# A change to a kernel

A Trainium2 kernel in raw Bass. Each change is traced through the code before it is run; then its result is given, and at the end why.

## The inputs

The reference program's inputs, by name, type and shape:

~~~text
x: float32 [8, 256, 256]
ctx_512: float32 [8, 64, 64]
L0_attn_weight: float32 [2, 256]
L0_attn_bias: float32 [256]
L0_attn_decay_value: float32 [2, 1]
L0_xattn_Wq: float32 [256, 256]
L0_xattn_Wkv_expand: float32 [512, 64]
L0_xattn_Wout: float32 [256, 256]
L0_ffn_router_w: float32 [256, 8]
L0_ffn_gate_w: float32 [8, 256, 256]
L0_ffn_up_w: float32 [8, 256, 256]
L0_ffn_down_w: float32 [8, 256, 256]
L0_ffn_shared_gate_w: float32 [256, 256]
L0_ffn_shared_up_w: float32 [256, 256]
L0_ffn_shared_down_w: float32 [256, 256]
L1_attn_W_q: float32 [256, 256]
L1_attn_W_kv: float32 [256, 256]
L1_attn_W_o: float32 [256, 256]
L1_xattn_Wq: float32 [2048, 256]
L1_xattn_w_kc_q: float32 [16, 128, 192]
L1_xattn_w_kc_kv: float32 [16, 128, 64]
L1_xattn_W_qr: float32 [16, 192, 64]
L1_xattn_W_kr: float32 [16, 64, 64]
L1_xattn_Wo: float32 [256, 2048]
L1_ffn_w_gate_up: float32 [2048, 256]
L1_ffn_w_proj: float32 [256, 1024]
~~~

## The kernel

This version passes the check below. Parts that the changes do not touch are left out, as marked.

~~~python
import concourse.bass as bass
from concourse import mybir
from contextlib import ExitStack
import numpy as np
F32, F16, BF16, I32 = mybir.dt.float32, mybir.dt.float16, mybir.dt.bfloat16, mybir.dt.int32
ALU = mybir.AluOpType
ACT = mybir.ActivationFunctionType
AX = mybir.AxisListType
P = 128
NB, S, D = 8, 256, 256
T = S // P
C = D // P
L, DC = 64, 64
NH = 16
HD = D // NH
NP = NH // 2
NE = 8
KQ, DCQ, R = 128, 192, 64
# ... lines 19 to 24 stand in the diff
PARTS = 4
ETILES = 8
NT = -(-(NTOK // P + NE - 1) // ETILES) * ETILES
VW = 2 * HD + 2
# ... lines 29 to 85 left out
class Engine:
    def __init__(self, queue, sem):
        self.q, self.sem, self.count, self.seen = queue, sem, 0, {}
    def done(self, inst):
        inst.then_inc(self.sem, 1)
        self.count += 1
        return (self.sem, self.count)
    def wait(self, *tokens):
        for token in tokens:
            if token is None:
                continue
            if isinstance(token, list):
                self.wait(*token)
                continue
            sem, value = token
            if self.seen.get(id(sem), 0) < value:
                self.q.wait_ge(sem, value)
                self.seen[id(sem)] = value
class Dma:
    def __init__(self, sem):
        self.sem, self.count = sem, 0
    def start(self, queue, out, in_):
        queue.dma_start(out, in_).then_inc(self.sem, 16)
        self.count += 16
# ... lines 110 to 129 stand in the diff
        sems = []
        def sem(name):
            s = ctx.enter_context(nc.semaphore(name))
            sems.append(s)
# ... lines 134 to 138 left out
        pe, act, dve, pool, sp = (Engine(q, sem("s_" + n)) for n, q in (
# ... lines 140 to 142 left out
        def dma_group(name):
            d = Dma(sem(name))
# ... lines 145 to 152 left out
        banks = [Bank(ctx.enter_context(nc.psum_tensor(f"bank{i}", [P, 512], F32))) for i in range(8)]
        ring = Ring(pe, banks)
        def meet():
            for d in dmas:
                if d.count:
                    sp.wait((d.sem, d.count))
# ... lines 159 to 161 left out
            for e in engines:
                e.count, e.seen = 0, {}
# ... lines 164 to 170 stand in the diff
            ap, dt, shape = K[name]
# ... lines 172 to 182 left out
        w_fgu = sb("w_fgu", [P, C, 2 * FH], BF16)
# ... lines 184 to 206 left out
        def split(ps, pair_, after, also=None):
            hi, lo = pair_
            act.wait(after, also)
            th = act.done(nc.scalar.activation(hi, ps, ACT.Copy))
            dve.wait(after, also, th)
            tl = dve.done(nc.vector.tensor_tensor(lo, ps, hi, ALU.subtract))
            return [th, tl]
# ... lines 214 to 219 left out
        def transposes(blocks, after, dt=F32):
            b = ring.take()
            pe.wait(after)
            view = b.t[:, :] if dt == F32 else b.t[:, :].bitcast(dt)
            for (c0, m, src) in blocks:
                n = src.shape[0]
                last = nc.tensor.transpose(view[0:m, c0:c0 + n], src, (ident if dt == F32 else ident_bf)[0:n, 0:n])
            return b, view, pe.done(last)
        with ExitStack() as pre:
# ... lines 229 to 237 left out
            wrow = sb("wrow", [P, S], F32, pre)
            wcol = sb("wcol", [P, C], F32, pre)
            dv = sb("dv", [P, 2], F32, pre)
            ones32 = sb("ones32", [P, P], F32, pre)
            power = [sb(f"power{n}", [P, 2, C], F32, pre) for n in range(2)]
            diag = [sb(f"diag{n}", [P, C, P], F32, pre) for n in range(2)]
            pw = [sb(f"pw{n}", [P, C, S], F32, pre) for n in range(2)]
# ... lines 245 to 289 left out
                    last = nc.tensor.matmul(b.t[:, n * S + c * P:n * S + (c + 1) * P], ones32[:], diag[n][:, c, :], start=True, stop=True)
# ... lines 291 to 301 stand in the diff
            t = dve.done(nc.vector.tensor_tensor(pw[0][:], pw[0][:], dmask[:], ALU.mult))
            split(pw[0][:], cut(w_mix, slice(None)), t)
            split(raw_r[:], cut(w_router, slice(None)), t_w)
            split(raw_sg[:], cut(w_sgu, slice(None)), t_w)
# ... lines 306 to 347 left out
        def layernorm(U, y_ready):
# ... lines 349 to 360 left out
            for t in range(T):
# ... lines 362 to 370 stand in the diff
            for t in range(T):
                for c in range(chunks):
                    last = mm3(o[:, t * D:(t + 1) * D], cut(lhs, slice(None), c, slice(t * P, (t + 1) * P)),
                               cut(w, slice(None), c, slice(None)), c == 0, c == chunks - 1)
            return pe.done(last)
        def add_to(U, dest, ps, a, after, scale=1.0):
            dve.wait(after)
            return dve.done(nc.vector.scalar_tensor_tensor(dest, ps[:, :].rearrange("p (t n) -> p t n", t=T), scale, a,
                                                           ALU.mult, ALU.add))
        def layer0(U, B, i):
            u = U.u
            tl = U.load.start(nc.sync, U.x[:], A["x"][bass.ds(i * UNITS + u, 1), :, :].rearrange("a (t p) n -> p (a t) n", p=P))
            for half in range(2):
# ... lines 384 to 405 stand in the diff
                k_ready = pool.done(nc.gpsimd.tensor_tensor(
                    B.kBD[part][:, :, :, :],
                    B.kT[part][:, :].rearrange("p (m k) -> p m k", m=C).unsqueeze(2).broadcast_to([P, C, 8, L]),
# ... lines 409 to 414 left out
            for j in range(2):
                v_ready = dve.done(nc.vector.scalar_tensor_tensor(B.vBD[1][:, :, j * HD:(j + 1) * HD], vp[:, :, j, :], kc["half_rows"][:, j:j + 1],
                                                                  B.vBD[0][:, :, j * HD:(j + 1) * HD], ALU.mult, ALU.subtract))
# ... lines 418 to 425 stand in the diff
                for c in range(C):
                    last = mm3(b.t[:, m * S:(m + 1) * S], cut(w_q0, slice(None), c, slice(m * P, (m + 1) * P)),
# ... lines 428 to 456 stand in the diff
                        o = b.t[:, n * S:(n + 1) * S]
                        kp = tuple(x[:, m, 2 * (p % 4):2 * (p % 4) + 2, :].rearrange("p a k -> p (a k)") for x in B.kBD)
                        nc.tensor.matmul(o, kp[0], B.qT[0][:, m, :], start=True, stop=False)
                        nc.tensor.matmul(o, kp[0], B.qT[1][:, m, :], start=False, stop=False)
# ... lines 461 to 481 stand in the diff
                        for t in range(T):
                            at = (t * 4 + p % 4) * VW
                            cols = slice(n * S + t * P, n * S + (t + 1) * P)
                            nc.tensor.matmul(bo.t[:, at:at + VW], B.ph[r][:, cols], B.vBD[0][:, p, :], start=True, stop=False)
# ... lines 486 to 513 stand in the diff
                for c in range(C):
# ... lines 515 to 520 stand in the diff
            wide = [P, T, NE]
# ... lines 522 to 528 left out
            hot = small(lambda: nc.vector.tensor_tensor(B.hot[:], kc["expert_m8"][:], B.first[:].unsqueeze(2).broadcast_to(wide), ALU.is_equal), tok)
# ... lines 530 to 535 stand in the diff
                o = b.t[:, t * NE:(t + 1) * NE]
# ... lines 537 to 553 left out
                                             B.xs[:, t, :], None).then_inc(s_scatter, 16)
# ... lines 555 to 560 stand in the diff
                        last = mm3(bb.t[:, k * S:(k + 1) * S], cut(w_sgu, slice(None), c, slice(base + m * P, base + (m + 1) * P)),
# ... lines 562 to 579 stand in the diff
            dve.wait(t)
            t = dve.done(nc.vector.tensor_tensor(dest, tmp, up, ALU.mult))
            bank.free = t
            return t
        def prepare(W, i):
# ... lines 585 to 591 left out
            for e in range(ne):
# ... lines 593 to 598 left out
                used = split(W.ed[:, e, :, :].rearrange("p c n -> p (c n)"), (edh, edl), t_e)
                yield
            sp.wait(used)
            nh = NH // PARTS
            hs = bass.ds(i * nh, nh)
            for o, src in ((W.cq, A["L1_xattn_w_kc_q"][hs, :, :].rearrange("h k q -> k h q")),
# ... lines 605 to 609 left out
                           (W.qr[:, 0, :, :], A["L1_xattn_W_qr"][hs, 0:96, :].rearrange("h q r -> q h r")),
                           (W.qr[:, 1, :, :], A["L1_xattn_W_qr"][hs, 96:192, :].rearrange("h q r -> q h r"))):
# ... lines 612 to 636 stand in the diff
                    nc.tensor.matmul(b.t[:, c * DC:(c + 1) * DC], W.t2[:, c * P:(c + 1) * P], W.t2[:, D:D + DC], start=True, stop=True)
                half = slice((j % 2) * DC, (j % 2 + 1) * DC)
                pe.wait(t3)
# ... lines 640 to 645 stand in the diff
                yield
            sp.wait(t3, f1, f2)
            for o, src in ((W.raw[:, 0:1024].rearrange("p (j n) -> p j n", j=4),
# ... lines 649 to 678 left out
            t = pool.done(nc.gpsimd.tensor_tensor(W.qb, W.qa, W.w16, ALU.subtract))
# ... lines 680 to 690 stand in the diff
        def prepare_all(W, i):
            for k in range(PARTS // TURNS):
                yield from prepare(W, i * (PARTS // TURNS) + k)
        class Box:
            pass
        def interleave(gens, lag=0):
            gens, rounds = list(gens), 0
            left = set(range(len(gens)))
            while left:
                for n in sorted(left):
                    if rounds >= n * lag:
                        try:
                            next(gens[n])
                        except StopIteration:
                            left.remove(n)
                rounds += 1
        with ExitStack() as scope:
            units, boxes = [], []
            for u in range(UNITS):
# ... lines 710 to 724 left out
                pf = sb(f"pf{u}", [P, 512], F32, scope)
# ... lines 726 to 760 left out
            with nc.Fori(0, TURNS) as i:
                seen_ready = [None, None]
# ... lines 763 to 769 stand in the diff
# ... lines 770 to 836 left out
        def expert_tile(X, i, n):
            row = nc.sync.value_load(tile_rows[0:1, bass.ds(i * ETILES + n, 1)], min_val=0, max_val=NE * REGION - P)
# ... lines 839 to 844 stand in the diff
            pe.wait(xT)
            gu = tuple(w[:, bass.ds(e_pe, 1), :].rearrange("p a n -> p (a n)") for w in w_egu)
            dn = tuple(w[:, bass.ds(e_pe, 1), :].rearrange("p a n -> p (a n)") for w in w_ed)
# ... lines 848 to 856 stand in the diff
            pe.wait(hT)
# ... lines 858 to 863 stand in the diff
# ... lines 864 to 876 left out
        def rsqrt(x, y, tmp, after):
# ... lines 878 to 882 left out
            dve.wait(after)
# ... lines 884 to 890 left out
        def layer1(U, B, i):
# ... lines 892 to 910 left out
            t = pool.done(nc.gpsimd.tensor_tensor(B.kv[:], B.kv[:], B.rot[:], ALU.add))
            pool.wait(t)
            for j in range(2):
# ... lines 914 to 951 stand in the diff
                o = b.t[:, t * D:(t + 1) * D]
                for s in range(t + 1):
                    m = kc["up_to"] if s == t else kc["all_ones"]
# ... lines 955 to 960 stand in the diff
            d4 = B.direct.rearrange("p t (a n) -> p t a n", a=2)
            x4 = B.cross.rearrange("p t (a n) -> p t a n", a=2)
            dve.done(nc.vector.tensor_tensor(B.direct, B.qc, b.t[:, :].rearrange("p (t n) -> p t n", t=T), ALU.mult))
# ... lines 964 to 967 left out
            v4 = B.qc.rearrange("p t (a n) -> p t a n", a=2)
            n0 = NH
            pool.done(nc.gpsimd.tensor_tensor(v4[:, :, 0, n0:], d4[:, :, 0, n0:], d4[:, :, 1, n0:], ALU.subtract))
# ... lines 971 to 988 stand in the diff
                    p = 2 * g + n
# ... lines 990 to 1061 stand in the diff
                    pe.wait(outs[p // 2])
                    last = mm3(b.t[:, t * D:(t + 1) * D], tuple(x[:, p // 2, (p % 2) * S + t * P:(p % 2) * S + (t + 1) * P] for x in B.oT),
                               cut(w_lo, slice(None), p, slice(None)), p == 0, p == NP - 1)
# ... lines 1065 to 1105 stand in the diff
                    pe.wait(hs[m])
                    for part in range(2):
                        last = nc.tensor.matmul(b.t[:, t * D:(t + 1) * D], B.hT[part][:, m, t * P:(t + 1) * P], w_fp[:, m, :],
                                                start=(m == 0 and part == 0), stop=(m == FH // P - 1 and part == 1))
            y_mm = pe.done(last)
            bs = ring.take()
            pe.wait(sqs)
# ... lines 1113 to 1118 stand in the diff
            tok = pool.done(nc.gpsimd.tensor_tensor(B.inv[:], B.inv[:], minus_half[:, 0:T], ALU.pow))
# ... lines 1120 to 1129 left out
        with ExitStack() as scope:
            units, boxes = [], []
# ... lines 1132 to 1135 left out
            for u in range(UNITS):
# ... lines 1137 to 1152 left out
                def part(first, words, dt=F32):
                    a = area[:, first:first + words]
# ... lines 1155 to 1160 stand in the diff
                B.vT = tuple(part(3072 + 256 * k, 256, F16).rearrange(tn, t=C) for k in range(2))
                B.oT = B.qT = tuple(part(1024 * k, 1024, F16).rearrange("p (g n) -> p g n", g=NP // 2) for k in range(2))
                B.hT = tuple(part(1024 * k, 1024, F16).rearrange("p (m n) -> p m n", n=S) for k in range(2))
                B.ph, B.pl = ([part(2048 + 256 * (2 * k + r), 256, F16) for r in range(2)] for k in range(2))
                B.pf = [part(3072, 512)] * 2
                B.of = part(3584, 512).rearrange("p (n t e) -> p n t e", n=2, t=T)
                B.hf, B.s1, B.sg = part(2048, 512), part(2560, 512), part(3072, 512)
                units.append(U)
# ... lines 1169 to 1175 stand in the diff
        "L0_ffn_shared_up_w", "L0_ffn_shared_down_w", "L1_attn_W_q", "L1_attn_W_kv", "L1_attn_W_o", "L1_xattn_Wq",
# ... lines 1177 to 1198 left out
~~~

## The check

Each version is built for the chip and then run in the instruction-level simulator with its race detector on. The run must end, and the outputs must be finite and agree with the reference within bounds. A version can fail by a data race, a semaphore race, a deadlock, NaN or inf, wrong values, a read of memory that it has not written, or a refusal by the build. The simulator fills memory that was never written with NaN and refuses most reads of bytes that still belong to an earlier tile.

## Change 1, to the kernel above

~~~diff
--- before.py
+++ after.py
@@ -19,6 +19,7 @@
 FH = 1024
 GRP = 64
 NTOK = NB * S
+LAG0, LAG1 = 3, 3
 REGION = NTOK
 UNITS = 4
 TURNS = NB // UNITS
@@ -110,20 +111,28 @@
         return (self.sem, self.count)
 class Bank:
     def __init__(self, tensor):
-        self.t, self.free, self.held = tensor, None, False
+        self.t, self.after, self.taken = tensor, None, False
+    @property
+    def free(self):
+        return self.after
+    @free.setter
+    def free(self, tokens):
+        self.after, self.taken = tokens, False
 class Ring:
     def __init__(self, pe, banks):
         self.pe, self.banks, self.at = pe, banks, 0
-    def take(self, hold=False):
-        while True:
+    def room(self, n):
+        while sum(not b.taken for b in self.banks) < n:
+            yield
+    def take(self):
+        for _ in self.banks:
             b = self.banks[self.at % len(self.banks)]
             self.at += 1
-            if not b.held:
-                break
-        b.held = hold
-        self.pe.wait(b.free)
-        b.free = None
-        return b
+            if not b.taken:
+                self.pe.wait(b.after)
+                b.after, b.taken = None, True
+                return b
+        raise AssertionError("no free bank")
 def build(nc, A, K, out):
     ctx = ExitStack()
     with ctx:
@@ -164,7 +173,7 @@
             for d in dmas:
                 d.count = 0
             for b in banks:
-                b.free = None
+                b.after, b.taken = None, False
         kc = {}
         late = ("dft", "dft_back", "decay_steps", "decay_mask", "tile_no", "expert_no", "region_edges", "rope_cos", "rope_sin")
         def load_table(name, group, scope=None):
@@ -291,11 +300,11 @@
             t = pe.done(last)
             dve.wait(t)
             dve.done(nc.vector.tensor_tensor(wcol[:], wcol[:], power[0][:, 1, :], ALU.mult))
-            t = b.free = dve.done(nc.vector.tensor_tensor(wrow[:], wrow[:], b.t[:, S:2 * S], ALU.mult))
+            t = dve.done(nc.vector.tensor_tensor(wrow[:], wrow[:], b.t[:, S:2 * S], ALU.mult))
             dve.wait(t)
             for c in range(C):
-                dve.done(nc.vector.tensor_scalar(pw[0][:, c, :], b.t[:, 0:S], wcol[:, c:c + 1], None, ALU.mult))
-                b.free = dve.done(nc.vector.tensor_scalar(pw[1][:, c, :], wrow[:], power[1][:, 1, c:c + 1], None, ALU.mult))
+                t = b.free = dve.done(nc.vector.tensor_scalar(pw[0][:, c, :], b.t[:, 0:S], wcol[:, c:c + 1], None, ALU.mult))
+                t = dve.done(nc.vector.tensor_scalar(pw[1][:, c, :], wrow[:], power[1][:, 1, c:c + 1], None, ALU.mult))
             dve.wait((dve.sem, dve.count))
             t = dve.done(nc.vector.tensor_tensor(pw[0][:], pw[0][:], pw[1][:], ALU.add))
             dve.wait(t)
@@ -362,9 +371,12 @@
                 tok = dve.done(nc.vector.tensor_scalar(U.x[:, t, :], U.y[:, t, :], U.mv[:, t, 0:1], U.rstd[:, t:t + 1],
                                                        ALU.subtract, ALU.mult))
             U.x_ready = tok
+            yield
         def turn_x(U):
+            yield from ring.room(1)
             b, v, t = transposes([(c * S + s * P, P, U.x[:, s, c * P:(c + 1) * P])
                                           for c in range(C) for s in range(T)], U.x_ready)
+            yield
             U.xT_ready = b.free = split(v[:, :].rearrange("p (c n) -> p c n", c=C), cut(U.xT, slice(None)), t, U.xT_read)
         def project(U, lhs, w, chunks, o, ready):
             pe.wait(ready)
@@ -384,22 +396,28 @@
                 tl = U.load.start(nc.sync, B.ctx[half * L:(half + 1) * L, :],
                                   A["ctx_512"][bass.ds(i * UNITS + u, 1), :, :].rearrange("a l n -> (a l) n"))
             U.x_ready = tl
-            turn_x(U)
+            yield from turn_x(U)
+            yield from ring.room(1)
             b, v, t = transposes([(0, DC, B.ctx[:, :])], tl)
+            yield
             ctxT_ready = b.free = split(v[0:DC, 0:P], cut(B.ctxT, slice(None)), t)
             yield
             pool.wait(tl)
             xb = pool.done(nc.gpsimd.tensor_tensor(U.y[:], U.x[:], bias_row[:].unsqueeze(1).broadcast_to([P, T, D]), ALU.add))
+            yield from ring.room(1)
             b = ring.take()
             mixed = project(U, U.xT, w_mix, C, b.t, U.xT_ready)
             U.xT_read = mixed
+            yield
             y_ready = b.free = add_to(U, U.y[:], b.t, U.y[:], [mixed, xb])
+            yield from ring.room(1)
             b = ring.take()
             pe.wait(ctxT_ready)
             for m in range(C):
                 mm3(b.t[:, m * L:(m + 1) * L], cut(w_kv0, slice(None), slice(m * P, (m + 1) * P)),
                     cut(B.ctxT, slice(None), slice(0, L)), True, True)
             t = pe.done(mm3(b.t[:, D:2 * D], cut(B.ctxT, slice(None), slice(None)), cut(w_kv0, slice(None), slice(D, 2 * D)), True, True))
+            yield
             kv_read = split(b.t[:, 0:C * L], cut(B.kT, slice(None)), t)
             pool.wait(kv_read)
             for part in range(2):
@@ -418,8 +436,9 @@
             b.free = [kv_read, vh, v_ready]
             yield
             yield from layernorm(U, y_ready)
-            turn_x(U)
-            yield
+            yield from turn_x(U)
+            yield
+            yield from ring.room(1)
             b = ring.take()
             pe.wait(U.xT_ready)
             for m in range(C):
@@ -428,29 +447,35 @@
                                cut(U.xT, slice(None), c, slice(None)), c == 0, c == C - 1)
             t = pe.done(last)
             U.xT_read = t
+            yield
             q_ready = b.free = split(b.t[:, :].rearrange("p (m n) -> p m n", m=C), cut(B.qT, slice(None)), t)
             yield
-            pe.wait(q_ready, k_ready)
             for t in range(T):
                 for m in range(C):
+                    yield from ring.room(1)
+                    pe.wait(q_ready, k_ready)
                     b = ring.take()
                     last = nc.tensor.matmul(b.t[:, :], B.qT[0][:, m, t * P:(t + 1) * P],
                                             B.kBD[0][:, m, :, :].rearrange("p a k -> p (a k)"), start=True, stop=(t > 0))
                     if t == 0:
                         last = nc.tensor.matmul(b.t[:, :], ident_bf[:], kc["causal_rows"][:], start=False, stop=True)
                     tok = pe.done(last)
+                    yield
                     dve.wait(tok)
                     mx = b.free = dve.done(nc.vector.tensor_reduce(B.mx[:, t, m * 8:(m + 1) * 8],
                                                                    b.t[:, :].rearrange("p (h k) -> p h k", k=L), AX.X, ALU.max))
-                yield
+            yield
+            yield from ring.room(1)
             b, v, t = transposes([(t * P, NH, B.mx[:, t, :]) for t in range(T)], mx)
+            yield
             act.wait(t)
             mT = b.free = act.done(nc.scalar.activation(B.mT[:, :], v[0:NH, 0:S], ACT.Copy))
             yield
-            pe.wait(mT, v_ready)
             p_done, pf_read = {}, None
             for g in range(NP // 2 + 1):
+                yield from ring.room(2)
                 if g < NP // 2:
+                    pe.wait(mT, v_ready)
                     b = ring.take()
                     for n in range(2):
                         p, m = 2 * g + n, (2 * g + n) // 4
@@ -461,21 +486,11 @@
                         nc.tensor.matmul(o, kp[1], B.qT[0][:, m, :], start=False, stop=False)
                         nc.tensor.matmul(b.t[:, n * S:n * S + L], ident_bf[:], kc["causal_cols"][:], start=False, stop=False)
                         last = nc.tensor.matmul(o, kc["minus_head"][:, p, :], B.mT[:, :], start=False, stop=True)
-                    tok = pe.done(last)
-                    r = g % 2
-                    act.wait(tok, p_done.get(g - 2), pf_read)
-                    th = act.done(nc.scalar.activation(B.ph[r][:, :], b.t[:, :], ACT.Exp, scale=0.25))
-                    tf = act.done(nc.scalar.activation(B.pf[r][:, :], b.t[:, :], ACT.Exp, scale=0.25))
-                    b.free = tf
-                    dve.wait(tf, p_done.get(g - 2))
-                    tlow = dve.done(nc.vector.tensor_tensor(B.pl[r][:, :], B.pf[r][:, :], B.ph[r][:, :], ALU.subtract))
-                    pf_read = tlow
-                    parts = [th, tlow]
-                    yield
+                    scored = pe.done(last)
                 if g > 0:
                     r, k = (g - 1) % 2, (g - 1) // 2
                     if g % 2 == 1:
-                        bo = ring.take(hold=True)
+                        bo = ring.take()
                     pe.wait(prev)
                     for n in range(2):
                         p = 2 * (g - 1) + n
@@ -486,28 +501,41 @@
                             nc.tensor.matmul(bo.t[:, at:at + 2 * HD], B.ph[r][:, cols], B.vBD[1][:, p, :], start=False, stop=False)
                             last = nc.tensor.matmul(bo.t[:, at:at + VW], B.pl[r][:, cols], B.vBD[0][:, p, :], start=False, stop=True)
                     p_done[g - 1] = pe.done(last)
-                    if g % 2 == 0:
-                        both = bo.t[:, 0:8 * VW].rearrange("p (g w) -> p g w", w=VW)
-                        dve.wait(p_done[g - 1])
-                        tok = dve.done(nc.vector.reciprocal(B.rden[:], both[:, :, 2 * HD:VW]))
-                        dve.wait(tok)
-                        tok = bo.free = dve.done(nc.vector.tensor_tensor(
-                            B.of[:, k, :].rearrange("p (g j e) -> p g j e", g=8, j=2),
-                            both[:, :, 0:2 * HD].rearrange("p g (j e) -> p g j e", j=2),
-                            B.rden[:].unsqueeze(3).broadcast_to([P, 8, 2, HD]), ALU.mult))
-                        bo.held = False
+                yield
                 if g < NP // 2:
-                    prev = parts
+                    r = g % 2
+                    act.wait(scored, p_done.get(g - 2), pf_read)
+                    th = act.done(nc.scalar.activation(B.ph[r][:, :], b.t[:, :], ACT.Exp, scale=0.25))
+                    tf = b.free = act.done(nc.scalar.activation(B.pf[r][:, :], b.t[:, :], ACT.Exp, scale=0.25))
+                if g > 0 and g % 2 == 0:
+                    both = bo.t[:, 0:8 * VW].rearrange("p (g w) -> p g w", w=VW)
+                    dve.wait(p_done[g - 1])
+                    tok = dve.done(nc.vector.reciprocal(B.rden[:], both[:, :, 2 * HD:VW]))
+                    dve.wait(tok)
+                    tok = bo.free = dve.done(nc.vector.tensor_tensor(
+                        B.of[:, k, :].rearrange("p (g j e) -> p g j e", g=8, j=2),
+                        both[:, :, 0:2 * HD].rearrange("p g (j e) -> p g j e", j=2),
+                        B.rden[:].unsqueeze(3).broadcast_to([P, 8, 2, HD]), ALU.mult))
+                if g < NP // 2:
+                    dve.wait(tf, p_done.get(g - 2))
+                    pf_read = dve.done(nc.vector.tensor_tensor(B.pl[r][:, :], B.pf[r][:, :], B.ph[r][:, :], ALU.subtract))
+                    prev = [th, pf_read]
+                yield
+            yield from ring.room(1)
             b, v, t = transposes([(c * S + s * P, P, B.of[:, c, s * P:(s + 1) * P]) for c in range(C) for s in range(T)], tok)
+            yield
             o_ready = b.free = split(v[:, :].rearrange("p (c n) -> p c n", c=C), cut(B.oT, slice(None)), t)
             yield
+            yield from ring.room(1)
             b = ring.take()
             t = project(U, B.oT, w_o0, C, b.t, o_ready)
+            yield
             y_ready = b.free = add_to(U, U.y[:], b.t, U.x[:], t)
             yield
             yield from layernorm(U, y_ready)
-            turn_x(U)
-            yield
+            yield from turn_x(U)
+            yield
+            yield from ring.room(1)
             b = ring.take()
             pe.wait(U.xT_ready)
             for t in range(T):
@@ -515,6 +543,7 @@
                     last = mm3(b.t[:, t * NE:(t + 1) * NE], cut(U.xT, slice(None), c, slice(t * P, (t + 1) * P)),
                                cut(w_router, slice(None), c, slice(None)), c == 0, c == C - 1)
             tok = pe.done(last)
+            yield
             def small(make, *after):
                 dve.wait(*after)
                 return dve.done(make())
@@ -530,6 +559,7 @@
             gate = small(lambda: nc.vector.tensor_scalar(B.score[:], B.score[:], 0.5, 0.5, ALU.mult, ALU.add), gate)
             gate = small(lambda: nc.vector.tensor_tensor(B.xs, U.x[:], B.score[:].unsqueeze(2).broadcast_to([P, T, D]), ALU.mult), gate)
             yield
+            yield from ring.room(1)
             b = ring.take()
             pe.wait(hot, B.seen_ready[0])
             for t in range(T):
@@ -555,6 +585,7 @@
             yield
             hidden = []
             for m in range(C):
+                yield from ring.room(1)
                 bb = ring.take()
                 for k, base in ((0, 0), (1, D)):
                     for c in range(C):
@@ -562,18 +593,21 @@
                                    cut(U.xT, slice(None), c, slice(None)), c == 0, c == C - 1)
                 tok = pe.done(last)
                 U.xT_read = tok
-                h = swiglu(bb, bb.t[:, 0:S], bb.t[:, S:2 * S], B.sg[:, 0:S], B.hf[:, m * S:(m + 1) * S], tok, None)
+                yield
+                h = swiglu(bb, bb.t[:, 0:S], bb.t[:, S:2 * S], B.sg[:, 0:S], B.hf[:, m * S:(m + 1) * S], tok, hidden[-1] if hidden else None)
                 hidden.append(h)
                 yield
             h_ready = split(B.hf.rearrange("p (m n) -> p m n", m=C), cut(B.oT, slice(None)), hidden)
             yield
+            yield from ring.room(1)
             b = ring.take()
             t = project(U, B.oT, w_sd, C, b.t, h_ready)
+            yield
             t = b.free = add_to(U, U.y[:], b.t, U.x[:], t, 0.5)
             sp.wait(t)
             d_out.start(nc.sync, x_mid[bass.ds(i * UNITS + u, 1), :, :].rearrange("a (t p) n -> p (a t) n", p=P), U.y[:])
         def swiglu(bank, gate, up, tmp, dest, after, tmp_free):
-            act.wait(after, (dve.sem, dve.count) if dve.count else None)
+            act.wait(after, tmp_free)
             t = act.done(nc.scalar.activation(tmp, gate, ACT.Tanh, scale=0.5))
             dve.wait(t)
             t = dve.done(nc.vector.scalar_tensor_tensor(tmp, tmp, 1.0, gate, ALU.add, ALU.mult))
@@ -612,25 +646,34 @@
                 t_l = d_prep.start(nc.sync, o, src)
             yield
             for j in range(nh):
+                yield from ring.room(1)
                 b = ring.take()
                 pe.wait(t_l)
                 for q in range(2):
                     last = nc.tensor.matmul(b.t[0:96, q * D:(q + 1) * D], W.cq[:, j, q * 96:(q + 1) * 96], W.wq[:, j, :], start=True, stop=True)
                 t = pe.done(last)
+                yield
                 act.wait(t)
                 t1 = b.free = act.done(nc.scalar.activation(W.t1[:], b.t[0:96, :].rearrange("p (q n) -> p q n", q=2), ACT.Copy))
+                yield
+                yield from ring.room(1)
                 b = ring.take()
                 nc.tensor.transpose(b.t[0:R, D:D + DC], W.kr[:, j, :], ident[0:DC, 0:DC])
                 pe.wait(t1)
                 for q in range(2):
                     last = nc.tensor.matmul(b.t[0:R, 0:D], W.qr[:, q, j, :], W.t1[:, q, :], start=(q == 0), stop=(q == 1))
                 t = pe.done(last)
+                yield
                 act.wait(t)
                 t2 = b.free = act.done(nc.scalar.activation(W.t2[:], b.t[0:R, 0:D + DC], ACT.Copy))
                 yield
+                yield from ring.room(1)
                 b, v, t = transposes([(o * P, P, W.wo[:, o, j * KQ:(j + 1) * KQ]) for o in range(C)], None)
+                yield
                 act.wait(t)
                 t3 = b.free = act.done(nc.scalar.activation(W.t3[:], v[:, 0:D], ACT.Copy))
+                yield
+                yield from ring.room(1)
                 b = ring.take()
                 pe.wait(t2)
                 for c in range(C):
@@ -640,6 +683,7 @@
                 t = pe.done(nc.tensor.matmul(b.t[half, D:2 * D], W.ckv[:, j, :], W.t3[:], start=True, stop=True))
                 lq = tuple(x[:, :, bass.ds((i * nh + j) * DC, DC)] for x in w_lq)
                 lo = tuple(x[half, bass.ds(i * nh // 2 + j // 2, 1), :].rearrange("p a n -> p (a n)") for x in w_lo)
+                yield
                 f1 = split(b.t[:, 0:C * DC].rearrange("p (c n) -> p c n", c=C), lq, t)
                 f2 = split(b.t[half, D:2 * D], lo, t, f1)
                 b.free = f2
@@ -680,11 +724,15 @@
             pool.wait(t)
             t = pool.done(nc.gpsimd.tensor_tensor(W.qa, W.w16, W.qb, ALU.add))
             yield
+            yield from ring.room(1)
             b, v, t4 = transposes([(c * 512 + j * P, P, W.qa[:, j * D + c * P:j * D + (c + 1) * P]) for c in range(C) for j in range(4)], t, BF16)
+            yield
             act.wait(t4)
             b.free = act.done(nc.scalar.activation(w_fgu[:, :, bass.ds(i * 512, 512)], v[:, :].rearrange("p (c n) -> p c n", c=C), ACT.Copy))
+            yield from ring.room(1)
             b, v, t4 = transposes([(f * D + o * P, P, W.qa[:, 1024 + o * 256 + f * P:1024 + o * 256 + (f + 1) * P])
                                          for f in range(2) for o in range(C)], t, BF16)
+            yield
             act.wait(t4)
             W.free = [t, t4]
             b.free = act.done(nc.scalar.activation(w_fp[:, bass.ds(i * 2, 2), :], v[:, 0:512].rearrange("p (c n) -> p c n", c=2), ACT.Copy))
@@ -763,7 +811,7 @@
                 W.free = None
                 for U, B in zip(units, boxes):
                     B.seen_ready = seen_ready
-                interleave([layer0(U, B, i) for U, B in zip(units, boxes)] + [prepare_all(W, i)])
+                interleave([prepare_all(W, i)] + [layer0(U, B, i) for U, B in zip(units, boxes)], LAG0)
                 nc.sync.wait_ge(s_scatter, (i + 1) * (16 * T * UNITS))
                 meet()
         with ExitStack() as scope:
@@ -839,6 +887,7 @@
             e_pe = nc.tensor.value_load(tile_exp[0:1, bass.ds(i * ETILES + n, 1)], min_val=0, max_val=NE - 1)
             tl = X.load.start(nc.sync, X.x[:], sent[bass.ds(row, P), :])
             b, v, t = transposes([(c * P, P, X.x[:, c * P:(c + 1) * P]) for c in range(C)], tl)
+            yield
             xT = b.free = split(v[:, 0:D], cut(X.xT, slice(None)), t)
             yield
             b = ring.take()
@@ -848,9 +897,11 @@
             for c in range(C):
                 last = mm3(b.t[:, :], cut(X.xT, slice(None), slice(c * P, (c + 1) * P)), tuple(w[:, c * 2 * D:(c + 1) * 2 * D] for w in gu), c == 0, c == C - 1)
             t = pe.done(last)
+            yield
             h = swiglu(b, b.t[:, 0:D], b.t[:, D:2 * D], X.tmp[:], X.h[:], t, None)
             yield
             b, v, t = transposes([(c * P, P, X.h[:, c * P:(c + 1) * P]) for c in range(C)], h)
+            yield
             hT = b.free = split(v[:, 0:D], cut(X.hT, slice(None)), t)
             yield
             b = ring.take()
@@ -858,6 +909,7 @@
             for c in range(C):
                 last = mm3(b.t[:, 0:D], cut(X.hT, slice(None), slice(c * P, (c + 1) * P)), tuple(w[:, c * D:(c + 1) * D] for w in dn), c == 0, c == C - 1)
             t = pe.done(last)
+            yield
             act.wait(t)
             t = b.free = act.done(nc.scalar.activation(X.x[:], b.t[:, 0:D], ACT.Copy, scale=0.5))
             sp.wait(t)
@@ -914,38 +966,38 @@
                 t = pool.done(nc.gpsimd.tensor_scalar(B.kv2[:, j * DC:(j + 1) * DC], B.kv[:], kc["half_rows"][:, j:j + 1], None, ALU.mult))
             yield
             kv_ready = split(B.kv2[:], (B.kvd[0][:, 0:P], B.kvd[1][:]), t)
+            yield from ring.room(1)
             b, v, t = transposes([(0, P, B.kv2[:, :])], t)
+            yield
             kvT_ready = b.free = split(v[:, 0:P], cut(B.kvT, slice(None)), t)
             yield from layernorm(U, y_ready)
-            turn_x(U)
-            yield
-            sq_free = None
-            coef = []
-            for t in range(T):
+            yield from turn_x(U)
+            yield
+            for t in range(T):
+                yield from ring.room(1)
                 b = ring.take()
                 pe.wait(U.xT_ready)
                 for c in range(C):
                     last = mm3(b.t[:, :], cut(U.xT, slice(None), c, slice(t * P, (t + 1) * P)), cut(w_dft, slice(None), c, slice(None)), c == 0, c == C - 1)
                 tok = pe.done(last)
                 U.xT_read = tok
+                yield
                 act.wait(tok)
                 tok = act.done(nc.scalar.activation(B.sq[:, t, :], b.t[:, :], ACT.Square))
+                raw = b.free = act.done(nc.scalar.activation(B.qk[:, :, t, :], b.t[:, :].rearrange("p (a n) -> p a n", a=2), ACT.Copy))
                 dve.wait(tok)
                 n2 = dve.done(nc.vector.tensor_reduce(B.n2[:, t, :].rearrange("p (a h) -> p a h", a=2),
                                                       B.sq[:, t, :].rearrange("p (a k h) -> p a h k", a=2, h=NH), AX.X, ALU.add))
-                coef.append(b)
             rn = rsqrt(B.n2[:], B.rs[:], B.rt[:], n2)
-            yield
-            dve.wait(rn)
-            for t in range(T):
-                def scaled(dest, a):
-                    return dve.done(nc.vector.tensor_tensor(
-                        dest.rearrange("p (k h) -> p k h", h=NH), coef[t].t[:, a * D:(a + 1) * D].rearrange("p (k h) -> p k h", h=NH),
-                        B.rs[:, t, a * NH:(a + 1) * NH].unsqueeze(1).broadcast_to([P, 16, NH]), ALU.mult))
-                scaled(B.qc[:, t, :], 0)
-                coef[t].free = kn = scaled(B.kn[:, t, :], 1)
+            dve.wait(rn, raw)
+            for a, scaled in enumerate((B.qc, B.kn)):
+                kn = dve.done(nc.vector.tensor_tensor(
+                    scaled.rearrange("p t (k h) -> p t k h", h=NH), scaled.rearrange("p t (k h) -> p t k h", h=NH),
+                    B.rs[:, :, a * NH:(a + 1) * NH].unsqueeze(2).broadcast_to([P, T, 16, NH]), ALU.mult))
+            yield
             kn_ready = split(B.kn, cut(B.kns, slice(None)), kn)
             yield
+            yield from ring.room(1)
             b = ring.take()
             pe.wait(kn_ready)
             for t in range(T):
@@ -955,6 +1007,7 @@
                     for part in range(2):
                         last = nc.tensor.matmul(o, m[:], B.kns[part][:, s, :], start=(s == 0 and part == 0), stop=(s == t and part == 1))
             tok = pe.done(last)
+            yield
             dve.wait(tok)
             run = b.t[:, :].rearrange("p (t a n) -> p t a n", t=T, a=2)
             q4 = B.qc.rearrange("p t (a n) -> p t a n", a=2)
@@ -971,18 +1024,23 @@
             pool.done(nc.gpsimd.tensor_tensor(v4[:, :, 1, n0:], x4[:, :, 0, n0:], x4[:, :, 1, n0:], ALU.add))
             tok = pool.done(nc.gpsimd.tensor_copy(v4[:, :, :, 0:n0], d4[:, :, :, 0:n0]))
             yield
+            yield from ring.room(1)
             b, v, t = transposes([(c * S + s * P, P, B.qc[:, s, c * P:(c + 1) * P]) for c in range(C) for s in range(T)], tok)
+            yield
             vT = b.free = split(v[:, :].rearrange("p (c n) -> p c n", c=C), cut(B.vT, slice(None)), t)
             yield
+            yield from ring.room(1)
             b = ring.take()
             t = project(U, B.vT, w_o1, C, b.t, vT)
+            yield
             y_ready = b.free = add_to(U, U.y[:], b.t, U.x[:], t)
             yield
             yield from layernorm(U, y_ready)
-            turn_x(U)
+            yield from turn_x(U)
             yield
             q_ready = {}
             for g in range(NP // 2):
+                yield from ring.room(1)
                 b = ring.take()
                 pe.wait(U.xT_ready)
                 for n in range(2):
@@ -990,72 +1048,85 @@
                     for c in range(C):
                         last = mm3(b.t[:, n * S:(n + 1) * S], cut(w_lq, slice(None), c, slice(p * P, (p + 1) * P)), cut(U.xT, slice(None), c, slice(None)), c == 0, c == C - 1)
                 tok = pe.done(last)
+                yield
                 q_ready[g] = b.free = split(b.t[:, :], tuple(x[:, g, :] for x in B.qT), tok)
-                yield
             U.xT_read = tok
             pe.wait(kvT_ready)
             for t in range(T):
                 for g in range(NP // 4):
+                    yield from ring.room(1)
                     b = ring.take()
                     for n in range(4):
                         p = 4 * g + n
                         pe.wait(q_ready[p // 2])
                         last = nc.tensor.matmul(b.t[:, n * P:(n + 1) * P], B.qT[0][:, p // 2, (p % 2) * S + t * P:(p % 2) * S + (t + 1) * P], B.kvT[0][:], start=True, stop=True)
                     tok = pe.done(last)
+                    yield
                     dve.wait(tok)
                     mx = b.free = dve.done(nc.vector.tensor_reduce(B.mx[:, t, g * 8:(g + 1) * 8], b.t[:, :].rearrange("p (h k) -> p h k", k=L), AX.X, ALU.max))
-                    yield
+            yield
+            yield from ring.room(1)
             b, v, t = transposes([(t * P, NH, B.mx[:, t, :]) for t in range(T)], mx)
+            yield
             act.wait(t)
             mT = b.free = act.done(nc.scalar.activation(B.mT[:, :], v[0:NH, 0:S], ACT.Copy))
             yield
-            pe.wait(mT, kv_ready)
-            p_done, of_read, pf_read = {}, None, None
+            p_done, of_ready, of_read, pf_read = {}, {}, None, None
             outs = []
-            for g in range(NP // 2 + 1):
+            for g in range(NP // 2 + 2):
+                yield from ring.room(2)
                 if g < NP // 2:
+                    pe.wait(mT, kv_ready)
                     b = ring.take()
                     nc.tensor.matmul(b.t[:, :], B.kvT[0][:], B.qT[0][:, g, :], start=True, stop=False)
                     nc.tensor.matmul(b.t[:, :], B.kvT[0][:], B.qT[1][:, g, :], start=False, stop=False)
                     nc.tensor.matmul(b.t[:, :], B.kvT[1][:], B.qT[0][:, g, :], start=False, stop=False)
                     for n in range(2):
                         last = nc.tensor.matmul(b.t[:, n * S:(n + 1) * S], kc["minus_head"][:, 2 * g + n, :], B.mT[:, :], start=False, stop=(n == 1))
-                    tok = pe.done(last)
+                    scored = pe.done(last)
+                if g > 1:
+                    bt, v, of_read = transposes([(n * S + t * P, P, B.of[:, n, t, :]) for n in range(2) for t in range(T)], of_ready[g - 2])
+                yield
+                if g < NP // 2:
                     r = g % 2
-                    act.wait(tok, p_done.get(g - 2), pf_read)
+                    act.wait(scored, p_done.get(g - 2), pf_read)
                     th = act.done(nc.scalar.activation(B.ph[r][:, :], b.t[:, :], ACT.Exp))
-                    tf = act.done(nc.scalar.activation(B.pf[r][:, :], b.t[:, :], ACT.Exp))
-                    b.free = tf
+                    tf = b.free = act.done(nc.scalar.activation(B.pf[r][:, :], b.t[:, :], ACT.Exp))
+                if g > 1:
+                    bt.free = split(v[:, :], tuple(x[:, g - 2, :] for x in B.oT), of_read)
+                    outs.append(bt.free)
+                if g < NP // 2:
                     dve.wait(tf, p_done.get(g - 2))
-                    tlow = dve.done(nc.vector.tensor_tensor(B.pl[r][:, :], B.pf[r][:, :], B.ph[r][:, :], ALU.subtract))
-                    pf_read = tlow
-                    parts = [th, tlow]
-                    yield
-                if g > 0:
+                    pf_read = dve.done(nc.vector.tensor_tensor(B.pl[r][:, :], B.pf[r][:, :], B.ph[r][:, :], ALU.subtract))
+                    parts = [th, pf_read]
+                if 0 < g <= NP // 2:
+                    yield from ring.room(2)
                     r = (g - 1) % 2
-                    for n in range(2):
-                        bo = ring.take()
-                        pe.wait(prev)
+                    pair_banks = [ring.take() for n in range(2)]
+                    pe.wait(prev)
+                    for n, bo in enumerate(pair_banks):
                         for t in range(T):
                             at = t * (P + 2)
                             cols = slice(n * S + t * P, n * S + (t + 1) * P)
                             nc.tensor.matmul(bo.t[:, at:at + P + 2], B.ph[r][:, cols], B.kvd[0][:], start=True, stop=False)
                             nc.tensor.matmul(bo.t[:, at:at + P], B.ph[r][:, cols], B.kvd[1][:], start=False, stop=False)
                             last = nc.tensor.matmul(bo.t[:, at:at + P + 2], B.pl[r][:, cols], B.kvd[0][:], start=False, stop=True)
-                        tok = p_done[g - 1] = pe.done(last)
+                    p_done[g - 1] = pe.done(last)
+                    yield
+                    dve.wait(p_done[g - 1])
+                    for n, bo in enumerate(pair_banks):
                         both = bo.t[:, 0:T * (P + 2)].rearrange("p (t w) -> p t w", t=T)
-                        dve.wait(tok)
                         tok = dve.done(nc.vector.reciprocal(B.rden[:, n, :, :], both[:, :, P:P + 2]))
-                        dve.wait(tok, of_read)
-                        tok = bo.free = dve.done(nc.vector.tensor_tensor(
+                    dve.wait(tok, of_read)
+                    for n, bo in enumerate(pair_banks):
+                        both = bo.t[:, 0:T * (P + 2)].rearrange("p (t w) -> p t w", t=T)
+                        of_ready[g - 1] = bo.free = dve.done(nc.vector.tensor_tensor(
                             B.of[:, n, :, :].rearrange("p t (j e) -> p t j e", j=2), both[:, :, 0:P].rearrange("p t (j e) -> p t j e", j=2),
                             B.rden[:, n, :, :].unsqueeze(3).broadcast_to([P, T, 2, DC]), ALU.mult))
-                    b, v, of_read = transposes([(n * S + t * P, P, B.of[:, n, t, :]) for n in range(2) for t in range(T)], tok)
-                    done = b.free = split(v[:, :], tuple(x[:, g - 1, :] for x in B.oT), of_read)
-                    outs.append(done)
-                    yield
                 if g < NP // 2:
                     prev = parts
+                yield
+            yield from ring.room(1)
             b = ring.take()
             for t in range(T):
                 for p in range(NP):
@@ -1065,41 +1136,45 @@
                 if t == 0:
                     yield
             t = pe.done(last)
+            yield
             y_ready = b.free = add_to(U, U.y[:], b.t, U.x[:], t)
             yield
             yield from layernorm(U, y_ready)
-            turn_x(U)
-            yield
-            hs, sqs = [], None
-            h_done = {}
-            for m in range(FH // P):
-                b = ring.take()
-                pe.wait(U.xT_ready)
-                for k in range(2):
-                    for c in range(C):
-                        w = w_fgu[:, c, k * FH + m * P:k * FH + (m + 1) * P]
-                        for part in range(2):
-                            last = nc.tensor.matmul(b.t[:, k * S:(k + 1) * S], w, U.xT[part][:, c, :], start=(c == 0 and part == 0), stop=(c == C - 1 and part == 1))
-                tok = pe.done(last)
-                r = m % 2
-                act.wait(h_done.get(m - 2))
-                dve.wait(h_done.get(m - 2))
-                h = swiglu(b, b.t[:, 0:S], b.t[:, S:2 * S], B.sg[:, r * S:(r + 1) * S], B.hf[:, r * S:(r + 1) * S], tok, None)
-                parts = split(B.hf[:, r * S:(r + 1) * S], tuple(x[:, m, :] for x in B.hT), h)
-                hs.append(parts)
-                act.wait(h)
-                if m == 0:
-                    s = act.done(nc.scalar.activation(B.ss[:], B.hf[:, 0:S], ACT.Square))
-                    h_done[m] = [parts, s]
-                    sqs = s
-                else:
-                    act.wait(h_done[m - 1])
-                    s = act.done(nc.scalar.activation(B.s1[:, r * S:(r + 1) * S], B.hf[:, r * S:(r + 1) * S], ACT.Square))
-                    pool.wait(s, sqs)
-                    sqs = pool.done(nc.gpsimd.tensor_tensor(B.ss[:], B.ss[:], B.s1[:, r * S:(r + 1) * S], ALU.add))
-                    h_done[m] = [parts, s, sqs] if m > 1 else [parts, s]
-                yield
-            U.xT_read = tok
+            yield from turn_x(U)
+            yield
+            hs, sqs, h, used = [], None, {}, {}
+            NM = FH // P
+            for m in range(NM + 1):
+                if m < NM:
+                    yield from ring.room(1)
+                    b = ring.take()
+                    pe.wait(U.xT_ready)
+                    for k in range(2):
+                        for c in range(C):
+                            w = w_fgu[:, c, k * FH + m * P:k * FH + (m + 1) * P]
+                            for part in range(2):
+                                last = nc.tensor.matmul(b.t[:, k * S:(k + 1) * S], w, U.xT[part][:, c, :], start=(c == 0 and part == 0), stop=(c == C - 1 and part == 1))
+                    tok = U.xT_read = pe.done(last)
+                yield
+                if m > 0:
+                    q = m - 1
+                    r = slice(q % 2 * S, (q % 2 + 1) * S)
+                    hs.append(split(B.hf[:, r], tuple(x[:, q, :] for x in B.hT), h[q]))
+                    if q == 0:
+                        sqs = act.done(nc.scalar.activation(B.ss[:], B.hf[:, r], ACT.Square))
+                        used[q] = [hs[q], sqs]
+                    else:
+                        act.wait(sqs)
+                        s = act.done(nc.scalar.activation(B.s1[:, r], B.hf[:, r], ACT.Square))
+                        used[q] = [hs[q], s]
+                        pool.wait(s, sqs)
+                        sqs = pool.done(nc.gpsimd.tensor_tensor(B.ss[:], B.ss[:], B.s1[:, r], ALU.add))
+                if m < NM:
+                    r = slice(m % 2 * S, (m % 2 + 1) * S)
+                    dve.wait(used.get(m - 2))
+                    h[m] = swiglu(b, b.t[:, 0:S], b.t[:, S:2 * S], B.sg[:, r], B.hf[:, r], tok, h.get(m - 2))
+            yield
+            yield from ring.room(2)
             b = ring.take()
             for t in range(T):
                 for m in range(FH // P):
@@ -1113,6 +1188,7 @@
             for t in range(T):
                 last = nc.tensor.matmul(bs.t[:, t:t + 1], B.ss[:, t * P:(t + 1) * P], B.one[:], start=True, stop=True)
             tok = pe.done(last)
+            yield
             dve.wait(tok)
             tok = bs.free = dve.done(nc.vector.tensor_scalar(B.inv[:], bs.t[:, 0:T], 1.0 / (4 * FH), EPS32, ALU.mult, ALU.add))
             pool.wait(tok)
@@ -1155,6 +1231,7 @@
                     return a if dt == F32 else a.bitcast(dt)
                 tn = "p (t n) -> p t n"
                 B.got, B.qc, B.kn = (part(512 * k, 512).rearrange(tn, t=T) for k in range(3))
+                B.qk = part(512, 1024).rearrange("p (a t n) -> p a t n", a=2, t=T)
                 B.sq = part(1536, 1024).rearrange(tn, t=T)
                 B.direct, B.cross = B.sq[:, 0, :].rearrange(tn, t=T), B.sq[:, 1, :].rearrange(tn, t=T)
                 B.kns = tuple(part(2560 + 256 * k, 256, F16).rearrange(tn, t=T) for k in range(2))
@@ -1169,7 +1246,7 @@
                 boxes.append(B)
             meet()
             with nc.Fori(0, TURNS) as i:
-                interleave([layer1(U, B, i) for U, B in zip(units, boxes)])
+                interleave([layer1(U, B, i) for U, B in zip(units, boxes)], LAG1)
                 meet()
 _INS = ["x", "ctx_512", "L0_attn_weight", "L0_attn_bias", "L0_attn_decay_value", "L0_xattn_Wq", "L0_xattn_Wkv_expand",
         "L0_xattn_Wout", "L0_ffn_router_w", "L0_ffn_gate_w", "L0_ffn_up_w", "L0_ffn_down_w", "L0_ffn_shared_gate_w",
~~~

### Trace

1. Hunks in order.
- LAG0 and LAG1 are constants.
- Bank and Ring: `free` becomes a property that clears `taken`; `room(n)` yields; `take` skips taken banks and asserts if there is none. `meet` resets both fields.
- Pre phase: `b.free` moves to the `pw[0]` ops.
- layernorm and turn_x gain yields; turn_x is now a generator.
- layer0: rooms and yields, score loop reshaped, `swiglu` gets `hidden[-1]`.
- `swiglu`: the wait on all of DVE becomes `tmp_free`.
- prepare: rooms and yields. expert_tile: yields only.
- layer1: coefficients copied to new view `B.qk`, attention loop runs to NP//2+2, FFN loop staggered.
- interleave order and lags.

2. Pre phase. Bank columns S:2S are read by the `wrow` op and columns 0:S by `pw[0]` for c=0 and c=1. The last assignment is the c=1 token, on the same engine after the other two reads. No take stands between the two assignments. `dve.wait((dve.sem, dve.count))` still orders the `pw` add. Takes in lines 306 to 347 are left out, so whether each frees its bank cannot be read.

3. Can `room` spin for ever at trace time? Eight banks, four units and prepare. In layer0, g=1 takes b and bo, frees b, and keeps bo. At g=2 the unit asks room(2) while holding one. With all four units there, 4 are held and 4 free, so room(2) succeeds. g=3 takes a new bo after the g=2 one was freed; g=4 takes nothing and frees bo. Prepare holds at most one, and never across its own `room`. In layer1's attention loop, both calls of room(2) come with nothing held: b and bt are freed before `pair_banks`, and those two are freed before the closing yield. The FFN tail takes b and bs under one room(2), with no printed yield between. Some generator can always move.

4. Can `take` assert? Every printed take in layer0, layer1 and prepare follows a room in the same segment. expert_tile has no room. Each tile holds one bank at a time (`xT = b.free`, `swiglu` sets bank.free, `hT = b.free`, final copy), and ETILES is 8. Eight tiles hold at most 8. The driver lines are left out.

5. Deadlock on the chip. Every token waited on is returned by an instruction already emitted, and each queue is emitted in program order, so waits point backward only. `take` waits on `b.after`, which is set only after the readers are emitted.

6. layer0 softmax, first trips.
- g=0: scored, then `th`, `tf` (frees b), then `pf_read`; prev=[th, pf_read].
- g=1: scores, takes bo, `pe.wait(prev)` with r=0, gives p_done[0]. ACT then writes ph[1] and waits pf_read.
- g=2: p_done[1] is issued, then ACT writes ph[0] after `p_done.get(0)`, which is set. `r` is recomputed as g%2. DVE reads bo after p_done[1], with k=0.
- g=4: no score; p_done[3], k=1. `tok` is the last normalise, as the transposes need.

7. `swiglu` lost a wait; which ones covered hidden reuse? In layer0 m=1, `hidden[-1]` is the multiply that last reads `tmp`. For m=0 nothing is passed. The PE token `tok` follows PE's `pe.wait(hot, ...)`, so DVE work up to `hot` is finished; the layout of `B.sg` in layer0 is left out. In expert_tile, `X.tmp` has no earlier reader in the same trip if each tile has its own X. The printed `X.load.start` has no printed wait before it.

8. layer1, `B.sg` at words 3072..3584 lies over `B.pf` and `B.vT`. The last pf read is DVE's subtract at g=3. It feeds prev, which PE waits on; then bo, of, outs, the projection, layernorm, the transposes, xT_ready and finally tok. So ACT's Tanh is behind it by the chain. `B.hf` (2048..2560) over `B.ph`, and `B.s1` over `B.pl`, are behind p_done the same way.

9. FFN loop.
- m=0: swiglu into half 0.
- m=1: split of h[0], Square into ss, used[0]; swiglu into half 1.
- m=2: q=1: split, s1 half 1, pool add; then `dve.wait(used.get(0))` before hf half 0 and `h.get(0)` before sg half 0.
- m=8: only q=7, so hs has 8 entries.
The s1 half written at q was read by the pool add at q-2; `act.wait(sqs)` is on the add at q-1, which is later on that engine's semaphore. GpSimd cores are not ordered between instructions, but `pool.wait(s, sqs)` makes each add wait for the previous one, so q-1 implies q-2. The activation reads hf after `split` made ACT wait for h[q].

10. `B.qk`: part(512, 1024), viewed (a t n). a=0 is words 512..1023, which is qc; a=1 is 1024..1535, which is kn. Both sit inside one partition row and are fp32. The copy's source `(a n)` is [P,2,256], like its destination. `b.free = raw` comes after Square on ACT, and DVE no longer reads the bank. `dve.wait(rn, raw)` covers both t. The in-place scaling has shapes [P,T,16,NH] on each side, with rs unsqueezed at axis 2, and equals the old product. `kn` is the later of the two ops, so the wait in `split` also covers qc.

11. layer1 attention.
- g=1: `of` for group 0 is written with of_read None.
- g=2: transposes read it after of_ready[0]; then DVE rewrites `of` after that of_read.
- g=5: transposes group 3, with no score and no pair.
The rden RAW: `dve.wait(tok, of_read)` waits on the second reciprocal. oT aliases qT: the split writes column g-2 after a PE token later than scoring of g-2, and the max loop is earlier still. `pf` is one buffer and is guarded by pf_read. outs has 4 entries for p//2 in 0..3. In the output banks each t group ends before the next start clears the bank's bits, so no open partial sum is lost (the Trainium skill's PSUM page).

12. PSUM collisions across engines. `split` has DVE wait for th; the pair reads are DVE only; the score bank is ACT only; swiglu has DVE wait for Tanh; a reused bank waits on `after`. PE never writes a bank that another engine still reads.

13. prepare: t1, t2 and t3 are overwritten by ACT after a PE token later than the previous j's reads, and `W.free` holds the last transposes. `seen_ready` is read after room, in the same segment as the matmuls; where it is updated is left out.

14. Weighing. No printed line breaks an order or a value. The riskiest new access is ACT's write of `B.sg` without the DVE wait; `tmp_free` and the PE chain of step 8 close it for layer1. What remains is unseen: the layer0 aliases and bank frees in the omitted setup. The forecast is a pass.

Verdict before the run: it passes the check (chance of passing: 80 in 100).

### Result

The version passed the check.

## Why change 1 passed

A near version failed with a data race:

~~~text
RaceCondition: Single-core race (core 0)
WRITE(ph3_0) without proper synchronization with prior op READ(ph3_0) which is DVE instruction #272, but this WRITE is only synchronized with DVE instructions through #270.
Prior Instruction I-2653 : DVE TensorTensor wait:S[s_dve]>=248 out=[dt.float32@first_y3_set:[[512, 128], [1, 256]]] in=[dt.float32@ph3_0_set:[[256, 128], [1, 256]], dt.float32@bank0_set+256:[[512, 128], [1, 256]]] op=AluOpType.mult  update:S[s_dve]++1
Current Instruction I-2689 : ACT Activation wait:S[s_pe]>=128 out=[dt.float32@ph3_0_set:[[256, 128], [1, 256]]] in=[dt.float32@bank3_set:[[512, 128], [1, 256]], 0, 0.5, 0] func=ActivationFunctionType.Tanh  update:S[s_act]++1
~~~

From that version to this one:

~~~diff
--- before.py
+++ after.py
@@ -595,5 +595,5 @@
                 U.xT_read = tok
                 yield
-                h = swiglu(bb, bb.t[:, 0:S], bb.t[:, S:2 * S], B.sg[:, 0:S], B.hf[:, m * S:(m + 1) * S], tok, None)
+                h = swiglu(bb, bb.t[:, 0:S], bb.t[:, S:2 * S], B.sg[:, 0:S], B.hf[:, m * S:(m + 1) * S], tok, hidden[-1] if hidden else None)
                 hidden.append(h)
                 yield
~~~

It could most easily have broken in layer0's shared-expert loop. The change replaces `act.wait(after, (dve.sem, dve.count) if dve.count else None)` in `swiglu` with `act.wait(after, tmp_free)`, so ACT no longer waits for all DVE work before Tanh writes `tmp`. Both trips, m=0 and m=1, pass the same `tmp`, `B.sg[:, 0:S]`.

At m=0 the last reader of `tmp` is the DVE multiply `tensor_tensor(dest, tmp, up, ALU.mult)`. At m=1 `tok` comes from PE matmuls that read `U.xT` and weights, so it orders nothing after that multiply. The passing line hands over `hidden[-1]`, the multiply's own token.

The near version passed `None` there. Its message names the pair: I-2653, the DVE multiply reading `ph3_0` and `bank0`, and I-2689, the ACT Tanh writing `ph3_0` from `bank3`. The write was synchronized only through DVE #270, and the read is #272. `ph3_0` is therefore the storage of `B.sg` in that unit.

In the kernel before the change, the wait on the whole DVE count protected this pair. The deciding rule, that a write must be ordered after an earlier read on another engine, comes from the message. The overview page also calls unsynced concurrent access a real hazard.

The trace in hindsight. Step 7 decided it: "In layer0 m=1, `hidden[-1]` is the multiply that last reads `tmp`." That is the ordering the near version lacked. Step 14 names the same write as the riskiest access, though it cites step 8 for layer1 only. 

Steps 2, 4, 7 and 13 each rested partly on left-out lines and said so. The message shows that layer0's `B.sg` lies on `ph3_0`, the alias step 7 could not see. The pass settles, for the simulator only, the bank frees, the expert driver and the update of `seen_ready`; the chip was not run.

To carry over. When a helper's wait on an engine's whole count is narrowed to named tokens, check every caller that reuses one scratch buffer across trips, and find the token of its last reader on the other engine.
